# Two routed expert feed-forward layers with a top-eight attention between them

A Trainium2 kernel in Tile, and a series of changes to it. Each change is traced through the code, then its result is given.

Eight sequences are loaded as transposed columns for the gate logits and as row tiles `xin`; `stats`, `ready` and `normalise` turn the rows into layer-normed rows in `rows_d`, while `keep_rows` stores the residual in `out`. Two generators, `halves[0]` and `halves[1]`, sort each half's tokens into expert tiles of 256 slots, interleaved through the list `steps`. Each `ExpertTile` gathers its rows, runs its matmuls on TensorE and adds the weighted results into `out`. As sequences complete, `attention` and `finish` run between matmuls and pass their rows to the second FFN. Tile supplies the semaphores and the slots of each tag, and inside `tc.manual_schedule()` the written order is the order on each engine.

## The inputs

The reference program's inputs, by name, type and shape:

~~~text
L0_attn_x: float32 [8, 512, 256]
L0_attn_W_q: float32 [32, 256]
L0_attn_W_k: float32 [32, 256]
L0_attn_gain: float32 [256]
L0_attn_bias: float32 [256]
L0_attn_log_mix: float32 []
L0_attn_log_scale: float32 []
L0_ffn_gate_w: float32 [8, 256]
L0_ffn_w1: float32 [8, 512, 256]
L0_ffn_w2: float32 [8, 256, 512]
L0_ffn_w3: float32 [8, 512, 256]
~~~

## The kernel

This version passes the check below. Parts that the changes do not touch are left out, as marked.

~~~python
import math
from contextlib import ExitStack, nullcontext
import concourse.bass as bass
import concourse.tile as tile
from concourse import mybir
from concourse.masks import make_identity
from concourse._compat import with_exitstack
F32 = mybir.dt.float32
I32 = mybir.dt.int32
U32 = mybir.dt.uint32
AF = mybir.ActivationFunctionType
ALU = mybir.AluOpType
AX = mybir.AxisListType
PSUM = bass.MemoryType.PSUM
DRAM = bass.MemoryType.DRAM
P = 128
SLOTS = 256
PAD = SLOTS
EPS = 1e-5
NEG = -3.4028234663852886e38
HIT = 3.0e38
MASKED = -1.0e9
# ... lines 23 to 37 left out
):
    nc = tc.nc
    B, T, D = x.shape
    DH = wqT.shape[1]
    E = gwT.shape[1]
    KD = D // P
    FF = wexp.shape[1] // (3 * KD)
    KF = FF // P
    NC = T // P
    NJ = B * NC
    N = B * T
    NH = SLOTS // P
    def most_tiles(m):
        return (2 * m + E * (SLOTS - 1)) // SLOTS
    def least_full(m):
        return max((2 * m - E * (SLOTS - 1) + SLOTS - 1) // SLOTS, 0)
    NT = most_tiles(N)
    NG = NT * NH
    const = ctx.enter_context(tc.tile_pool(name="const", bufs=1))
    dram = ctx.enter_context(tc.tile_pool(name="dram", bufs=1, space=DRAM))
    wpool = ctx.enter_context(tc.tile_pool(name="wpool", bufs=3))
    work = ctx.enter_context(tc.tile_pool(name="work", bufs=2))
    small = ctx.enter_context(tc.tile_pool(name="small", bufs=4))
    route_pool = ctx.enter_context(tc.tile_pool(name="route", bufs=1))
    ps_h = ctx.enter_context(tc.tile_pool(name="ps_h", bufs=3, space=PSUM))
    ps_x = ctx.enter_context(tc.tile_pool(name="ps_x", bufs=1, space=PSUM))
    ps_y = ctx.enter_context(tc.tile_pool(name="ps_y", bufs=1, space=PSUM))
    ps_a = ctx.enter_context(tc.tile_pool(name="ps_a", bufs=3, space=PSUM))
    ident = const.tile([P, P], F32, tag="ident", name="ident")
    make_identity(nc, ident)
    ones = const.tile([P, P], F32, tag="ones", name="ones")
    nc.vector.memset(ones, 1.0)
    zeros = const.tile([P, D], F32, tag="zeros", name="zeros")
    nc.vector.memset(zeros, 0.0)
    before = const.tile([P, P], F32, tag="before", name="before")
    nc.gpsimd.affine_select(
        out=before, in_=ones, pattern=[[1, P]], compare_op=ALU.is_gt, fill=0.0, base=0, channel_multiplier=-1
    )
    def iota(name, shape, pattern, base=0, channel_multiplier=0):
        t = const.tile(shape, F32, tag=name, name=name)
        nc.gpsimd.iota(
            t, pattern=pattern, base=base, channel_multiplier=channel_multiplier, allow_small_or_imprecise_dtypes=True
        )
        return t
# ... lines 82 to 90 left out
    HALF = B // 2 * NC
    keep = const.tile([P, E, HALF], F32, tag="keep", name="keep")
    nc.vector.memset(keep, 1.0)
    nc.vector.memset(keep[:, :, 0:1], 0.0)
    gw_sb = const.tile([P, KD, E], F32, tag="gw_sb", name="gw_sb")
    nc.scalar.dma_start(gw_sb, gwT.rearrange("(k p) e -> p k e", p=P))
    gmean = const.tile([P, E], F32, tag="gmean", name="gmean")
    pgm = ps_a.tile([P, E], F32, tag="pa", name="pgm")
# ... lines 99 to 101 left out
    gwc = const.tile([P, KD, E], F32, tag="gwc", name="gwc")
    nc.vector.tensor_sub(gwc, gw_sb, gmean.unsqueeze(1).to_broadcast([P, KD, E]))
    wkq_sb = const.tile([P, KD, P // DH, DH], F32, tag="wkq_sb", name="wkq_sb")
    gain_sb = const.tile([P, D], F32, tag="gain_sb", name="gain_sb")
    bias_sb = const.tile([P, D], F32, tag="bias_sb", name="bias_sb")
    mix_in = const.tile([P, 1], F32, tag="mix_in", name="mix_in")
    scale_in = const.tile([P, 1], F32, tag="scale_in", name="scale_in")
    mix = const.tile([P, 1], F32, tag="mix", name="mix")
    rest = const.tile([P, 1], F32, tag="rest", name="rest")
    mix_gain = const.tile([P, D], F32, tag="mix_gain", name="mix_gain")
    scale = const.tile([P, 1], F32, tag="scale", name="scale")
    def load_parameters():
        for n in range(P // DH):
            nc.sync.dma_start(wkq_sb[:, :, n, :], (wqT if n % 2 else wkT).rearrange("(k p) h -> p k h", p=P))
        nc.sync.dma_start(gain_sb, gain.to_broadcast([P, D]))
        nc.sync.dma_start(bias_sb, bias.to_broadcast([P, D]))
        nc.sync.dma_start(mix_in, log_mix.to_broadcast([P, 1]))
        nc.sync.dma_start(scale_in, log_scale.to_broadcast([P, 1]))
    def derive_parameters():
        nc.scalar.activation(mix, mix_in, AF.Sigmoid)
        nc.vector.tensor_scalar(rest, mix, -1.0, 1.0, ALU.mult, ALU.add)
        nc.vector.tensor_scalar(mix_gain, gain_sb, mix, None, ALU.mult)
        sp_abs = const.tile([P, 1], F32, tag="sp_abs", name="sp_abs")
        nc.vector.scalar_tensor_tensor(sp_abs, scale_in, -1.0, scale_in, ALU.mult, ALU.min)
        sp_exp = const.tile([P, 1], F32, tag="sp_exp", name="sp_exp")
        nc.scalar.activation(sp_exp, sp_abs, AF.Exp)
        sp_log = const.tile([P, 1], F32, tag="sp_log", name="sp_log")
        nc.scalar.activation(sp_log, sp_exp, AF.Ln, bias=1.0)
        nc.vector.scalar_tensor_tensor(scale, scale_in, 0.0, sp_log, ALU.max, ALU.add)
        nc.vector.tensor_scalar(scale, scale, 0.01, None, ALU.add)
    first = []
    for i in range(2):
        t = const.tile([P, 2 * P], F32, tag=f"first{i}", name=f"first{i}")
        nc.vector.memset(t[:, P:], -MASKED)
        first.append(t)
    later = const.tile([P, P], F32, tag="later", name="later")
    nc.gpsimd.affine_select(
        out=later, in_=zeros[:, :P], pattern=[[-1, P]], compare_op=ALU.is_gt, fill=MASKED, base=0, channel_multiplier=1
    )
    queries = []
    for i in range(2):
        t = const.tile([P, T], F32, tag=f"queries{i}", name=f"queries{i}")
        nc.vector.memset(t, 0.0)
        queries.append(t)
    def moments(mv, src, chunks, name):
        stats = small.tile([P, NC, 6], F32, tag="stats", name=f"stats_{name}_{chunks[0]}")
        for c in chunks:
            nc.vector.bn_stats(stats[:, c, :], src[:, c, :])
            nc.vector.bn_aggr(mv[:, c, :], stats[:, c, :])
    def inverse_root(y, var, name):
        n = var.shape[-1]
        v = small.tile([P, n], F32, tag="ln_v", name=f"v_{name}")
        nc.vector.tensor_scalar(v, var, EPS, None, ALU.add)
        half = small.tile([P, n], I32, tag="ln_half", name=f"half_{name}")
        nc.vector.tensor_scalar(half, v.bitcast(I32), 1, None, ALU.logical_shift_right)
        guess = small.tile([P, n], I32, tag="ln_guess", name=f"guess_{name}")
        nc.vector.tensor_scalar(guess, half, -1.0, float(0x5F3759DF), ALU.mult, ALU.add)
        last = guess.bitcast(F32)
        for i in range(3):
            if i == 1:
                yield
            a = small.tile([P, n], F32, tag="ln_a", name=f"a{i}_{name}")
            nc.vector.scalar_tensor_tensor(a, last, -0.5, v, ALU.mult, ALU.mult)
            nc.vector.tensor_mul(a, a, last)
            z = y if i == 2 else small.tile([P, n], F32, tag=f"ln_y{i}", name=f"y{i}_{name}")
            nc.vector.scalar_tensor_tensor(z, a, 1.5, last, ALU.add, ALU.mult)
            last = z
    def normalised(src, mv, y, name):
        xn = work.tile([P, NC, D], F32, tag="xn", name=f"xn_{name}", bufs=3)
        for c in range(NC):
            nc.vector.tensor_scalar(
                xn[:, c, :], src[:, c, :], mv[:, c, 0:1], y[:, c : c + 1], ALU.subtract, ALU.mult
            )
        return xn
    def transposed(xn, name):
        xnT = work.tile([P, KD, T], F32, tag="xnT", name=f"xnT_{name}")
        for k in range(KD):
            pt = ps_a.tile([P, 512], F32, tag="pa", name=f"pt_{name}_{k}")
            for c in range(NC):
                nc.tensor.transpose(pt[:, c * P : (c + 1) * P], xn[:, c, k * P : (k + 1) * P], ident)
            nc.scalar.copy(xnT[:, k, :], pt[:, :T])
        return xnT
    class Ffn:
        def __init__(self, name, i):
            self.name, self.row_of = name, row_of[i]
            self.base = PAD + i * N
            def state(tag, shape):
                return const.tile(shape, F32, tag=f"{tag}_{name}", name=f"{tag}_{name}")
# ... lines 190 to 199 left out
            for t in (self.count, self.offset, self.table, self.owner, self.done):
                nc.gpsimd.memset(t, 0.0)
        def gates(self, b, columns):
            pg = ps_a.tile([P, NC, E], F32, tag="pa", name=f"pg_{self.name}_{b}")
            for c in range(NC):
                for k in range(KD):
                    nc.tensor.matmul(
                        pg[:, c, :],
                        lhsT=columns[:, k, c * P : (c + 1) * P],
                        rhs=gwc[:, k, :],
                        start=(k == 0),
                        stop=(k == KD - 1),
                    )
            nc.scalar.copy(self.logits[:, :, b * NC : (b + 1) * NC], pg.rearrange("p c e -> p e c"))
    rows_d = dram.tile([PAD + 2 * N, D], F32, tag="rows_d", name="rows_d")
    def clear_rows():
        for t in (rows_d, out):
            nc.sync.dma_start(
                t[:PAD, :].rearrange("(h p) d -> p h d", p=P), zeros.unsqueeze(1).to_broadcast([P, PAD // P, D])
            )
    def seq_rows(t, ffn, b):
        return t[ffn.base + b * T : ffn.base + (b + 1) * T, :].rearrange("(c p) d -> p c d", p=P)
    def ffn_begin(b, src, ffn):
        name = f"{ffn.name}_{b}"
        nc.sync.dma_start(seq_rows(out, ffn, b), src)
        mv = small.tile([P, NC, 2], F32, tag="mv", name=f"mv_{name}")
# ... lines 226 to 238 left out
    def route(ffn, s0, S, select, times=False, share=False):
        name = f"{ffn.name}_{s0}"
        J = S * NC
        ids = most_tiles((s0 + S) * T)
        ng = ids * NH
        js = slice(s0 * NC, s0 * NC + J)
        def rt(shape, tag, dt=F32):
            n = math.prod(shape[1:])
            room = route_pool.tile([P, sizes.setdefault(tag, n)], dt, tag=tag, name=f"{tag}_{name}")
            axes = "abc"[: len(shape) - 1]
            kinds = dict(zip(axes, shape[1:]))
            return room[:, :n].rearrange(f"p ({' '.join(axes)}) -> p {' '.join(axes)}", **kinds)
        def jb(t):
            return t.unsqueeze(1).to_broadcast([P, E, J])
        def eb(t):
            return t.unsqueeze(2).to_broadcast([P, E, J])
        def over_experts(dst, src, op):
            nc.vector.tensor_reduce(dst, src.rearrange("p e j -> p j e"), AX.X, op)
        def flat(t):
            return t.rearrange("p e j -> p (e j)")
# ... lines 259 to 281 left out
        yield
        if not times:
            yield
        pc = ps_a.tile([P, 2, E * J], F32, tag="pa", name=f"pc_{name}")
# ... lines 286 to 322 left out
        def by_expert(t):
            return t.rearrange("p s e -> p e s")
# ... lines 325 to 354 left out
        yield
        wts = rt([P, 2, J], "wts")
        den = rt([P, J], "den")
        nc.vector.tensor_scalar(den, e2, 1.0, None, ALU.add)
        nc.vector.reciprocal(den, den)
        nc.vector.tensor_scalar(wts[:, 0, :], den, 0.5, None, ALU.mult)
        nc.vector.tensor_mul(wts[:, 1, :], e2, wts[:, 0, :])
        yield
        def spread(t):
            return t.unsqueeze(3).to_broadcast([P, E, S, NC])
        by_seq = place.rearrange("p e (s c) -> p e s c", c=NC)
        dest = rt([P, E, S, NC], "dest")
# ... lines 367 to 387 left out
        if select.kind != "rest":
# ... lines 389 to 391 left out
            some = rt([P, E], "some")
            nc.vector.tensor_scalar(some, left_i, float(P if select.kind == "last" else SLOTS - 1), None, ALU.is_lt)
            partial = rt([P, E], "partial")
            nc.vector.tensor_add(partial, offs[:, :, S], tiles[:, S, :])
# ... lines 396 to 398 left out
            nc.vector.tensor_tensor(ffn.full, part_of, opened[:, S, E - 1 : E], ALU.is_lt)
            nc.vector.tensor_sub(ffn.full, ffn.full, ffn.part)
        yield
        pl = ps_a.tile([P, 2, ng], F32, tag="pa", name=f"pl_{name}")
        R = 4
        def chunks(t, r):
            return t.rearrange("p i j -> p (i j)")[:, r : r + R].unsqueeze(2)
        def multiply(r, in_lane, put):
            for q in range(R):
                nc.tensor.matmul(
                    pl, lhsT=in_lane[:, q, :], rhs=put[:, q, :, :ng], start=(r + q == 0), stop=(r + q == 2 * J - 1)
                )
        choice = select.choose()
        built = []
        for r in range(0, 2 * J, R):
            if len(built) > 1:
                multiply(*built.pop(0))
            in_lane = small.tile([P, R, P], F32, tag="in_lane", name=f"in_lane_{name}_{r}", bufs=3)
            nc.vector.tensor_tensor(
                in_lane, lane_of.unsqueeze(1).to_broadcast([P, R, P]), chunks(lane, r).to_broadcast([P, R, P]),
                ALU.is_equal,
            )
            in_group = small.tile([P, R, NG], F32, tag="in_group", name=f"in_group_{name}_{r}", bufs=2)
            nc.vector.tensor_tensor(
                in_group[:, :, :ng], group_of[:, :ng].unsqueeze(1).to_broadcast([P, R, ng]),
                chunks(group, r).to_broadcast([P, R, ng]), ALU.is_equal,
            )
            if not times:
                yield
                if built:
                    multiply(*built.pop(0))
            put = small.tile([P, R, 2, NG], F32, tag="put", name=f"put_{name}_{r}", bufs=3)
            (nc.gpsimd if times else nc.vector).tensor_mul(
                put[:, :, 0, :ng], in_group[:, :, :ng], chunks(value, r).to_broadcast([P, R, ng])
            )
            if share:
                for q in range(R):
                    w = wts.rearrange("p i j -> p (i j)")[:, r + q : r + q + 1]
                    nc.scalar.activation(put[:, q, 1, :ng], in_group[:, q, :ng], AF.Copy, scale=w)
            else:
                (nc.gpsimd if times else nc.vector).tensor_mul(put[:, :, 1, :ng], in_group[:, :, :ng], chunks(wts, r).to_broadcast([P, R, ng]))
            built.append((r, in_lane, put))
            next(choice, None)
            yield
        if not times:
            yield
        while built:
            multiply(*built.pop(0))
            if built:
                yield
        yield from choice
        yield
        known = ffn.table[:, :, :ids, :]
        nc.vector.tensor_add(known, known, pl.rearrange("p n (t h) -> p n t h", h=NH))
        yield
        yield from select.give(ids)
    class Select:
        def __init__(self, ffn, s0, p0, p1, kind, others=None):
            self.ffn, self.p0, self.take, self.kind = ffn, p0, p1 - p0, kind
            self.others, self.shared = others, NT - p0 if others else 0
            self.name = f"{ffn.name}_s{s0}"
            self.tokens = self.wslot = self.wrow = self.ends = None
        def rt(self, shape, tag):
            return route_pool.tile(shape, F32, tag=f"sel_{tag}", name=f"{tag}_{self.name}")
        def choose(self):
            ffn, take, name = self.ffn, self.take, self.name
            free = self.rt([P, 2], "free")
            nc.vector.tensor_scalar(free[:, 0:1], ffn.done, -1.0, 1.0, ALU.mult, ALU.add)
            if self.kind != "rest":
                nc.vector.tensor_mul(free[:, 0:1], free[:, 0:1], ffn.full)
            nc.vector.tensor_copy(free[:, 1:2], ffn.part if self.kind == "last" else ffn.done)
            yield
            pk = ps_a.tile([P, 2, 2], F32, tag="pa", name=f"pk_{name}")
            for i, lhsT in enumerate((before, ones)):
                nc.tensor.matmul(pk[:, i, :], lhsT=lhsT, rhs=free, start=True, stop=True)
            yield
            rank = self.rt([P, 2, 2], "rank")
            nc.vector.tensor_copy(rank, pk)
            spot = self.rt([P, 2], "spot")
            if self.kind == "last":
                nc.vector.tensor_add(spot[:, 0:1], rank[:, 0, 1:2], rank[:, 1, 0:1])
# ... lines 480 to 484 left out
                self.ends = const.tile([P, 2], I32, tag=f"ends_{name}", name=f"ends_{name}")
# ... lines 486 to 489 left out
            elif self.others:
                nc.vector.tensor_scalar(spot[:, 1:2], self.others.ffn.tiles, -float(self.p0), 0.0, ALU.add, ALU.max)
                nc.vector.tensor_add(spot[:, 0:1], rank[:, 0, 0:1], spot[:, 1:2])
            else:
                nc.vector.tensor_copy(spot[:, 0:1], rank[:, 0, 0:1])
            self.visit = self.rt([P, NT], "visit")
# ... lines 496 to 505 left out
            pw = ps_a.tile([P, NT], F32, tag="pa", name=f"pw_{name}")
            nc.tensor.matmul(pw[:, :take], lhsT=self.owners, rhs=self.visit[:, :take], start=True, stop=True)
            yield
            wrow = const.tile([P, take], I32, tag=f"wrow_{name}", name=f"wrow_{name}")
# ... lines 510 to 514 left out
        def give(self, ids):
            ffn, take, name = self.ffn, self.take, self.name
            pT = ps_a.tile([P, 2, NH, P], F32, tag="pa", name=f"pT_{name}")
# ... lines 518 to 524 left out
            po = ps_a.tile([P, 2, NH, take], F32, tag="pa", name=f"po_{name}")
# ... lines 526 to 531 left out
            tokens = const.tile([P, NH, take], I32, tag=f"tokens_{name}", name=f"tokens_{name}")
            wslot = const.tile([P, NH, take], F32, tag=f"wslot_{name}", name=f"wslot_{name}")
# ... lines 534 to 544 left out
    def gather(dst, table, index):
        nc.gpsimd.indirect_dma_start(
            out=dst,
            out_offset=None,
            in_=table,
            in_offset=bass.IndirectOffsetOnAxis(ap=index.bitcast(U32), axis=0),
        )
    class ExpertTile:
        def __init__(self, i, tokens, select, columns):
            self.name, self.i, self.routed, self.columns = f"{select.name}_{i}", i, select, columns
            self.rows_d, self.acc_d = (t[: select.ffn.base + tokens, :] for t in (rows_d, out))
            self.w = None
            self.place = lambda pool, shape, tag, name, **kw: pool.tile(shape, F32, tag=tag, name=name, **kw)
        def fetch_weights(self):
            i, w = self.i, self.place(wpool, [P, 3 * KD * FF], tag="w", name=f"w_{self.name}")
            row = nc.sync.value_load(self.routed.wrow[0:1, i : i + 1], min_val=0, max_val=(E - 1) * P)
            nc.sync.dma_start(w, wexp[bass.ds(row, P), :])
            self.w1 = w[:, : KD * FF].rearrange("p (k f) -> p k f", k=KD)
            self.w3 = w[:, KD * FF : 2 * KD * FF].rearrange("p (k f) -> p k f", k=KD)
            self.w2 = w[:, 2 * KD * FF :].rearrange("p (k d) -> p k d", k=KF)
            self.w = w
        def fetch_rows(self):
            self.rows = []
            for h, c in enumerate(self.columns):
                xr = self.place(wpool, [P, D], tag=f"xr{h}", name=f"xr{h}_{self.name}")
                gather(xr, self.rows_d, self.routed.tokens[:, c : c + 1])
                self.rows.append(xr)
        def turn(self):
            pt = self.place(ps_x, [P, KD, SLOTS], tag="px", name=f"ptx_{self.name}")
            for k in range(KD):
                for h, xr in enumerate(self.rows):
                    nc.tensor.transpose(pt[:, k, h * P : (h + 1) * P], xr[:, k * P : (k + 1) * P], ident)
            self.xT = self.place(work, [P, KD, SLOTS], tag="xT", name=f"xT_{self.name}")
            nc.vector.tensor_copy(self.xT, pt)
        def up(self, f, half=None):
            slots = slice(0, SLOTS) if half is None else slice(half * P, (half + 1) * P)
            if f == 0 and not half:
                self.g = self.place(work, [P, KF, SLOTS], tag="g", name=f"g_{self.name}")
# ... lines 583 to 595 left out
        def down(self, h):
            if h == 0:
                self.py = self.place(ps_y, [P, NH, D], tag="py", name=f"py_{self.name}")
            for f in range(KF):
                nc.tensor.matmul(
                    self.py[:, h, :],
                    lhsT=self.g[:, f, h * P : (h + 1) * P],
                    rhs=self.w2[:, f, :],
                    start=(f == 0),
                    stop=(f == KF - 1),
                )
        def put(self, h):
            c = slice(self.columns[h], self.columns[h] + 1)
            y = self.place(work, [P, D], tag=f"y{h}", name=f"y{h}_{self.name}", bufs=3)
            nc.scalar.activation(y, self.py[:, h, :], AF.Copy, scale=self.routed.wslot[:, c])
            add = nc.gpsimd.indirect_dma_start(
                out=self.acc_d,
                out_offset=bass.IndirectOffsetOnAxis(ap=self.routed.tokens[:, c].bitcast(U32), axis=0),
# ... lines 614 to 619 left out
    def attention(b, x1):
        mv = small.tile([P, NC, 2], F32, tag="mv", name=f"mv_at_{b}")
        moments(mv, x1, range(NC // 2), f"at_{b}")
        yield
        moments(mv, x1, range(NC // 2, NC), f"at_{b}")
        y = small.tile([P, NC], F32, tag="ln_y", name=f"y_at_{b}")
        yield
        yield from inverse_root(y, mv[:, :, 1], f"at_{b}")
        yield
        xn = normalised(x1, mv, y, f"at_{b}")
        own = work.tile([P, NC, D], F32, tag="own", name=f"own_{b}")
        nc.gpsimd.tensor_mul(own, xn, mix_gain.unsqueeze(1).to_broadcast([P, NC, D]))
        nc.gpsimd.tensor_add(own, own, bias_sb.unsqueeze(1).to_broadcast([P, NC, D]))
        yield
        yield
        xnT = transposed(xn, f"at_{b}")
        yield
        pq = ps_a.tile([P, 512], F32, tag="pa", name=f"pq_{b}")
# ... lines 638 to 642 left out
        kq = work.tile([P, T], F32, tag="kq", name=f"kq_{b}")
# ... lines 644 to 646 left out
        nc.scalar.activation(q[:DH], pq[DH : 2 * DH, :T], AF.Copy, scale=1.0 / math.sqrt(DH))
        nc.gpsimd.memset(q[:DH, 0:1], 0.0)
        after = work.tile([P, D], F32, tag="after", name=f"after_{b}")
        nc.gpsimd.tensor_add(after, xn[:, 1, :], xn[:, 2, :])
        for c in range(3, NC):
            nc.gpsimd.tensor_add(after, after, xn[:, c, :])
        yield
        sims, hits, scores, exs, exTs = {}, {}, {}, {}, {}
        def similar(c):
            W = (c + 1) * P
            rows = slice(c * P, W)
            psim = ps_a.tile([P, 512], F32, tag="pa", name=f"psim_{b}_{c}")
# ... lines 659 to 662 left out
            sim = work.tile([P, T], F32, tag="sim", name=f"sim_{b}_{c}")
# ... lines 664 to 669 left out
        def choose(c):
            W, sim = (c + 1) * P, sims[c]
            top = small.tile([P, 8], F32, tag="top", name=f"top_{b}_{c}")
            nc.vector.max(top, sim[:, :W])
            hit = work.tile([P, T], F32, tag="hit", name=f"hit_{b}_{c}")
            nc.vector.match_replace(hit[:, :W], top, sim[:, :W], HIT)
            nc.vector.tensor_scalar(hit[:, :W], hit[:, :W], HIT, MASKED, ALU.is_lt, ALU.mult)
            if c == 0:
                nc.vector.tensor_tensor(hit[:, :P], hit[:, :P], later, ALU.min)
            hits[c] = hit
        def score(c):
            W, hit = (c + 1) * P, hits[c]
            psc = ps_a.tile([P, 512], F32, tag="pa", name=f"psc_{b}_{c}")
            nc.tensor.matmul(psc[:, :W], lhsT=q[:, c * P : W], rhs=kq[:, :W], start=True, stop=True)
            sc = first[b % 2] if c == 0 else work.tile([P, W], F32, tag=f"sc{c}", name=f"sc_{b}_{c}")
            nmax = small.tile([P, 1], F32, tag=f"nmax{c}", name=f"nmax_{b}_{c}")
            nc.vector.tensor_tensor_reduce(
                sc[:, :W], hit[:, :W], psc[:, :W], -1.0, HIT, ALU.add, ALU.min, nmax
            )
            scores[c] = sc, nmax
        def exponential(c):
            W = max(c + 1, 2) * P
            sc, nmax = scores[c]
            ex = work.tile([P, T], F32, tag="ex", name=f"ex_{b}_{c}")
            tot = small.tile([P, 1], F32, tag=f"tot{c}", name=f"tot_{b}_{c}")
            nc.scalar.activation(ex[:, :W], sc[:, :W], AF.Exp, bias=nmax, scale=-1.0, accum_out=tot)
            exs[c] = ex, tot
        def turn(c):
            W = max(c + 1, 2) * P
            if c == 0:
                ex, tot = exs[c]
                nc.vector.scalar_tensor_tensor(tot, ex[:, P : P + 1], float(T - 2 * P), tot, ALU.mult, ALU.add)
            pt = ps_a.tile([P, 512], F32, tag="pa", name=f"pte_{b}_{c}")
            for s in range(W // P):
                nc.tensor.transpose(pt[:, s * P : (s + 1) * P], exs[c][0][:, s * P : (s + 1) * P], ident)
            exT = work.tile([P, T], F32, tag="exT", name=f"exT_{b}_{c}")
            nc.vector.tensor_scalar(exT[:, :W], pt[:, :W], 0.0, None, ALU.max)
            exTs[c] = exT
        def message(c):
            W = max(c + 1, 2) * P
            pm = ps_a.tile([P, 512], F32, tag="pa", name=f"pm_{b}_{c}")
            for s in range(W // P):
                nc.tensor.matmul(
                    pm[:, :D],
                    lhsT=exTs[c][:, s * P : (s + 1) * P],
                    rhs=after if c == 0 and s == 1 else xn[:, s, :],
                    start=(s == 0),
                    stop=(s == W // P - 1),
                )
            part = small.tile([P, 1], F32, tag="part", name=f"part_{b}_{c}")
            nc.vector.reciprocal(part, exs[c][1])
            nc.vector.tensor_scalar(part, part, 0.0, rest, ALU.max, ALU.mult)
            msg = work.tile([P, D], F32, tag="msg", name=f"msg_{b}_{c}")
            nc.vector.scalar_tensor_tensor(msg, pm[:, :D], part, gain_sb, ALU.mult, ALU.mult)
            nc.vector.tensor_add(own[:, c, :], own[:, c, :], msg)
        steps = (similar, choose, score, exponential, turn, None, message)
        for j in range(NC + len(steps) - 1):
            for lag in (1, 3, 6, 4, 2, 0):
                if 0 <= j - lag < NC:
                    steps[lag](j - lag)
            yield
        finishing.append((b, finish(b, x1, own)))
    def finish(b, x1, own):
        while place != KF - 1:
            yield
        nc.scalar.activation(own, own, AF.Gelu)
        yield
        yield
        while age < 6:
            yield
        for c in range(0, NC, 2):
            part = slice(c, c + 2)
            nc.vector.scalar_tensor_tensor(x1[:, part, :], own[:, part, :], scale, x1[:, part, :], ALU.mult, ALU.add)
            yield
        yield
        yield from ffn_begin(b, x1, second)
    first_ffn, second = Ffn("f1", 0), Ffn("f2", 1)
    AHEAD = 3
    HALF_B = B // 2
    FIRST = 4
    assert FIRST <= least_full(HALF_B * T)
    begin = Select(first_ffn, 0, 0, FIRST, "full")
    others = Select(first_ffn, HALF_B, FIRST, NT, "rest")
    def first_complete(n):
        return max(most_tiles(n * T), FIRST + E)
    EARLY = NT - HALF_B - 1
    routes, later_tiles = {}, []
    s0, p0 = 0, EARLY
    for s1, p1 in ((3, EARLY + 6), (5, EARLY + 14), (7, EARLY + 20), (B, 2 * NT)):
        assert s1 == B or p1 - NT <= least_full(s1 * T)
        select = Select(second, s0, p0, p1, "last" if s1 == B else "full", None if s0 else others)
        routes[s1] = (second, s0, s1 - s0, select)
        later_tiles += [ExpertTile(i, s1 * T, select, (i, p1 - p0 + i)) for i in range(p1 - p0)]
        s0, p0 = s1, p1
    tiles = [ExpertTile(i, HALF_B * T, begin, (i, FIRST + i)) for i in range(FIRST)]
    tiles += [ExpertTile(i, N, others, (i, NT - FIRST + i)) for i in range(EARLY - FIRST)]
    tiles += later_tiles
    room = FF * 3 // T
    columns = []
    for b in range(B):
        if b % room == 0:
            w = wpool.tile([P, 3 * KD * FF], F32, tag="w", name=f"columns_{b}")
        columns.append(
            w[:, b % room * KD * T : (b % room + 1) * KD * T].rearrange("p (k t) -> p k t", k=KD)
        )
    xin, mv_x, shifts = [], [], [None] * B
    for i in range(2):
        mv_x.append(small.tile([P, HALF_B * NC, 2], F32, tag="mv_x", name=f"mv_x_{i}", bufs=2))
    ON_DVE = range(HALF_B)
    def load(b):
        tag, bufs = ("xin", 4) if b < HALF_B else ("x1", 3) if b < B - 1 else ("own", 2)
        xb = work.tile([P, NC, D], F32, tag=tag, name=f"xin_{b}", bufs=bufs)
        nc.sync.dma_start(xb, x[b].rearrange("(c p) d -> p c d", p=P))
        xin.append(xb)
    def chunks_of(b):
        i = b % HALF_B * NC
        return slice(i, i + NC)
    def stats(b, chunks=range(NC)):
        mv = mv_x[b // HALF_B][:, chunks_of(b)]
        if b in ON_DVE:
            moments(mv, xin[b], chunks, f"x_{b}")
        else:
            for c in chunks:
                junk = small.tile([P, D], F32, tag="silu", name=f"junk_{b}_{c}")
                nc.scalar.activation(junk, xin[b][:, c, :], AF.Copy, scale=-1.0 / D, accum_out=mv[:, c, 0:1])
            for c in chunks:
                junk = small.tile([P, D], F32, tag="silu", name=f"squares_{b}_{c}")
                nc.scalar.activation(junk, xin[b][:, c, :], AF.Square, bias=mv[:, c, 0:1], accum_out=mv[:, c, 1:2])
    def keep_rows(b):
        nc.sync.dma_start(seq_rows(out, first_ffn, b), xin[b])
    def deviation(half):
        mv, y = mv_x[half], first_ffn.rstd[:, half * HALF_B * NC : (half + 1) * HALF_B * NC]
        if half:
            nc.vector.tensor_scalar(mv[:, :, 1], mv[:, :, 1], 1.0 / D, None, ALU.mult)
        yield from inverse_root(y, mv[:, :, 1], f"x_{half}")
        shift = small.tile([P, HALF_B * NC], F32, tag="shift", name=f"shift_{half}", bufs=2)
        nc.vector.scalar_tensor_tensor(shift, mv[:, :, 0], 1.0 if half else -1.0, y, ALU.mult, ALU.mult)
        shifts[half] = shift
    def normalise(b, chunks=range(NC)):
        shift = shifts[b // HALF_B][:, chunks_of(b)]
        if chunks[0] == 0:
            normal[b] = work.tile([P, NC, D], F32, tag="xn", name=f"xn_f1_{b}", bufs=3)
        xn = normal[b]
        for c in chunks:
            y = first_ffn.rstd[:, b * NC + c : b * NC + c + 1]
            nc.scalar.activation(xn[:, c, :], xin[b][:, c, :], AF.Identity, bias=shift[:, c : c + 1], scale=y)
        if chunks[-1] == NC - 1:
            nc.sync.dma_start(seq_rows(rows_d, first_ffn, b), xn)
    normal = {}
    def gates(b):
        first_ffn.gates(b, columns[b])
    halves = [
        route(first_ffn, 0, HALF_B, begin, times=True),
        route(first_ffn, HALF_B, HALF_B, others, times=True, share=True),
    ]
    def half(i):
        next(halves[i], None)
    def ready(half):
        for _ in deviation(half):
            pass
    def opening():
        for b in range(HALF_B, B):
            for c in range(0, NC, 2):
                normalise(b, (c, c + 1))
                yield
            keep_rows(b)
    steps = [
        [(gates, 0)],
        [(stats, 0), (gates, 1)],
        [(stats, 1), (gates, 2)],
        [(stats, 2), (gates, 3)],
        [(half, 0), (stats, 3), (gates, 4)],
        [(half, 0), (stats, 4)],
        [(half, 0), (stats, 5)],
        [(half, 0), (gates, 5)],
        [(ready, 0), (half, 0)],
        [(half, 0)],
        [(half, 0)],
        [(half, 0), (gates, 6)],
        [(half, 0), (normalise, 0)],
        [(half, 0), (gates, 7), (normalise, 1)],
        [(half, 0), (normalise, 2)],
        [(half, 0), (normalise, 3)],
        [(half, 0), (half, 1), (stats, 6)],
        [(half, 0), (half, 1)],
        [(half, 0), (half, 1), (stats, 7)],
        [(half, 0), (half, 1)],
        [(half, 0), (half, 1)],
        [(half, 0), (half, 1)],
        [(half, 0), (half, 1)],
        [(half, 0), (ready, 1), (half, 1)],
        [(half, 0), (half, 1)],
        [(half, 0), (half, 1)],
        [(half, 0), (half, 1)],
        [(half, 0), (half, 1)],
    ]
    with tc.manual_schedule():
        def load_columns(b):
            nc.sync.dma_start(columns[b].rearrange("p k t -> p (k t)"), xT[b].rearrange("p k t -> p (k t)"))
        for b in range(HALF_B):
            load_columns(b)
            if b:
                load(b - 1)
        load(HALF_B - 1)
        clear_rows()
        for b in range(HALF_B, B):
            load_columns(b)
            load(b)
        load_parameters()
        for step in steps:
            for f, b in step:
                f(b)
        for b in range(HALF_B):
            keep_rows(b)
        while halves[0].gi_frame is not None:
            if begin.wrow is not None and tiles[0].w is None:
                tiles[0].fetch_weights()
            half(0)
        derive_parameters()
    routing = [halves[1]]
    WAIT = 2
    waiting = []
    finishing = []
    ended = 0
    at = 0
    age = 6
    def begun():
        nonlocal age
        for b in range(B):
            while not waiting or waiting[0][0] > at:
                yield
            age = 0
            yield from attention(b, waiting.pop(0)[1])
    attending = begun()
    apart = const.tile([P, 1], F32, tag="apart", name="apart")
    def finish_on():
        nonlocal ended
        if finishing:
            b, steps = finishing[0]
            next(steps, None)
            if steps.gi_frame is None:
                finishing.pop(0)
                ended = b + 1
                if ended in routes:
                    routing.append(route(*routes[ended]))
    def route_on():
        if routing and next(routing[0], None) is None and routing[0].gi_frame is None:
            routing.pop(0)
    place = 0
    opening_on = opening()
    opened = False
    def side(i):
        nonlocal place, age, opened
        place, age = i, age + 1
        opened = next(opening_on, True)
        route_on()
        finish_on()
        next(attending, None)
    fetched = 0
    def fetch(last):
        nonlocal fetched
        while fetched < min(last + 1, len(tiles)) and tiles[fetched].routed.tokens is not None:
            if tiles[fetched].w is None:
                tiles[fetched].fetch_weights()
            tiles[fetched].fetch_rows()
            fetched += 1
    def complete_rows(k):
        nonlocal loaded
        while loaded < B and k + 1 >= first_complete(loaded + 1) and loaded < ended + 3:
            x1 = work.tile([P, NC, D], F32, tag="x1", name=f"x1_{loaded}", bufs=3)
            load = nc.sync.dma_start(x1, seq_rows(out, first_ffn, loaded))
            tc.add_to_no_dep_group("complete rows", load.ins)
            waiting.append((max(first_complete(loaded + 1) - 1 + WAIT, k + 1), x1))
            loaded += 1
    loaded = 0
    WHOLE = EARLY + (2 * N - E * P) // SLOTS
    SOME = EARLY + 2 * N // SLOTS
    HALVES = NT + (2 * N + E * (P - 1)) // SLOTS
    with tc.manual_schedule():
        fetch(AHEAD - 1)
        tiles[0].turn()
        for at, t in enumerate(tiles[:WHOLE]):
# ... lines 952 to 963 left out
            t.down(1)
            add = t.put(0)
            if fetched == at + AHEAD and tiles[fetched].routed.wrow is not None and tiles[fetched].w is None:
                tiles[at + AHEAD].fetch_weights()
            nc.gpsimd.memset(apart, 0.0)
            other = t.put(1)
            tc.declare_no_dep(other.ins, add.ins, reason="other rows")
            fetch(at + AHEAD)
# ... lines 972 to 978 left out
    BACK = {"w": 3, "xr0": 3, "xr1": 3, "xT": 2, "px": 1, "g": 2, "ph": 3, "silu": 4, "py": 1, "y0": 3, "y1": 3}
    def place(pool, shape, tag, name, **kw):
        known = rooms.setdefault(tag, [])
        if len(known) < BACK[tag]:
            known.append(pool.tile(shape, F32, tag=tag, name=name, **kw))
        else:
            known.append(known[-BACK[tag]])
        return known[-1]
    for t in tiles[WHOLE:]:
        t.place = place
    for i in range(BACK["y1"]):
        place(work, [P, D], tag="y1", name=f"y1_{i}", bufs=3)
    adds = {}
    def half_tile(at, h):
        t = tiles[at]
        with tc.manual_schedule():
# ... lines 995 to 1000 left out
            t.down(h)
            add = t.put(h)
            if h == 0:
                adds[at] = add
            else:
                tc.declare_no_dep(add.ins, adds[at].ins, reason="other rows")
    def from_here(at):
        if at == len(tiles):
            return
        with tc.If(ends[1] > at) if at >= SOME else nullcontext():
            half_tile(at, 0)
            if at < HALVES:
                with tc.If(ends[0] > at):
                    half_tile(at, 1)
            from_here(at + 1)
# ... lines 1016 to 1028 left out
):
# ... lines 1030 to 1032 left out
    def up(w):
        e, f, d = w.shape
        return np.asarray(w).transpose(0, 2, 1).reshape(e, d // P, P, f).transpose(0, 2, 1, 3).reshape(e * P, -1)
# ... lines 1036 to 1051 left out
    args = [
        nc.dram_tensor(k, a.shape, mybir.dt.from_np(a.dtype), kind="ExternalInput").ap() for k, a in arrays.items()
    ]
    args.append(nc.dram_tensor("out_0", (PAD + 2 * b * t, d), F32, kind="ExternalOutput").ap())
# ... lines 1056 to 1060 left out
~~~

## The check

Each version is built for the chip and then run in the instruction-level simulator with its race detector on. The run must end, and the outputs must be finite and agree with the reference within bounds. A version can fail by a data race (a PSUM bank conflict among them), a semaphore race, a deadlock, NaN or inf, wrong values, a read of memory that it has not written, or a refusal by the build. The simulator fills memory that was never written with NaN and refuses most reads of bytes that still belong to an earlier tile. Tile gives a tile its slot at its first write; tiles of one tag take their slots in the order in which the code first writes them, while other ready work may be reordered; a deadlock over slots is found when the kernel is built.

## Change 1, to the kernel above

~~~diff
--- before.py
+++ after.py
@@ -746,7 +746,7 @@
     first_ffn, second = Ffn("f1", 0), Ffn("f2", 1)
     AHEAD = 3
     HALF_B = B // 2
-    FIRST = 4
+    FIRST = 6
     assert FIRST <= least_full(HALF_B * T)
     begin = Select(first_ffn, 0, 0, FIRST, "full")
     others = Select(first_ffn, HALF_B, FIRST, NT, "rest")
@@ -777,7 +777,7 @@
         mv_x.append(small.tile([P, HALF_B * NC, 2], F32, tag="mv_x", name=f"mv_x_{i}", bufs=2))
     ON_DVE = range(HALF_B)
     def load(b):
-        tag, bufs = ("xin", 4) if b < HALF_B else ("x1", 3) if b < B - 1 else ("own", 2)
+        tag, bufs = ("x1", 3) if HALF_B <= b < B - 1 else ("xin", 4)
         xb = work.tile([P, NC, D], F32, tag=tag, name=f"xin_{b}", bufs=bufs)
         nc.sync.dma_start(xb, x[b].rearrange("(c p) d -> p c d", p=P))
         xin.append(xb)
@@ -879,7 +879,7 @@
         for step in steps:
             for f, b in step:
                 f(b)
-        for b in range(HALF_B):
+        for b in range(1, HALF_B):
             keep_rows(b)
         while halves[0].gi_frame is not None:
             if begin.wrow is not None and tiles[0].w is None:
~~~

`FIRST` rises from 4 to 6, `xin_7` moves from tag `own` to `xin`, and the `keep_rows` loop after `steps` starts at 1. Two things are to be checked: whether the rows of sequence 0 reach `out` before any expert tile adds to them, and whether `xin_7` can get a slot of tag `xin` at the place where its load is written.

`keep_rows(b)` is the line that stores `xin[b]` into the first FFN's rows of `out`. Its callers are the loop, now `for b in range(1, HALF_B):`, and `opening()` for `range(HALF_B, B)`, so it runs for sequences 1 to 7. `clear_rows()` fills only `t[:PAD, :]`, and sequence 0 begins at row `PAD`. Its `T` rows are therefore never stored before `put` adds to them, and a sum with unwritten NaN is NaN. `complete_rows` loads them into the first `x1`, `finish` adds `own` times `scale` to that, and `ffn_begin` stores the result as sequence 0 of the second FFN.

`xin_7` is the fifth tile of a tag with 4 slots. Its load waits on `nc.sync` for `xin_0`, whose readers are now `stats(0)` on VectorE and `normalise(0)` on ScalarE. Both need only loads written ahead of it, so the slot is granted and the build succeeds.

Every element of sequence 0's rows in `out` is then not finite. A chip would add to whatever `out` held and would lose `x[0]` as well.

Verdict: it produces NaN or inf.

Result: the version produced NaN or inf.

~~~text
NonfiniteError: out_0 has 131072 nan elements, 100%
~~~

## Change 2, to the kernel above

~~~diff
--- before.py
+++ after.py
@@ -777,7 +777,7 @@
         mv_x.append(small.tile([P, HALF_B * NC, 2], F32, tag="mv_x", name=f"mv_x_{i}", bufs=2))
     ON_DVE = range(HALF_B)
     def load(b):
-        tag, bufs = ("xin", 4) if b < HALF_B else ("x1", 3) if b < B - 1 else ("own", 2)
+        tag, bufs = ("x1", 3) if HALF_B <= b < B - 1 else ("xin", 4)
         xb = work.tile([P, NC, D], F32, tag=tag, name=f"xin_{b}", bufs=bufs)
         nc.sync.dma_start(xb, x[b].rearrange("(c p) d -> p c d", p=P))
         xin.append(xb)
@@ -846,18 +846,22 @@
         [(half, 0)],
         [(half, 0)],
         [(half, 0), (gates, 6)],
-        [(half, 0), (normalise, 0)],
+        [(half, 0), (keep_rows, 0), (normalise, 0), (load, B - 1)],
         [(half, 0), (gates, 7), (normalise, 1)],
         [(half, 0), (normalise, 2)],
         [(half, 0), (normalise, 3)],
-        [(half, 0), (half, 1), (stats, 6)],
-        [(half, 0), (half, 1)],
+        [(half, 0), (stats, 6)],
+        [(half, 0)],
         [(half, 0), (half, 1), (stats, 7)],
         [(half, 0), (half, 1)],
         [(half, 0), (half, 1)],
         [(half, 0), (half, 1)],
+        [(half, 0), (ready, 1), (half, 1)],
         [(half, 0), (half, 1)],
-        [(half, 0), (ready, 1), (half, 1)],
+        [(half, 0), (half, 1)],
+        [(half, 0), (half, 1)],
+        [(half, 0), (half, 1)],
+        [(half, 0), (half, 1), (ready, 1)],
         [(half, 0), (half, 1)],
         [(half, 0), (half, 1)],
         [(half, 0), (half, 1)],
@@ -874,12 +878,13 @@
         clear_rows()
         for b in range(HALF_B, B):
             load_columns(b)
-            load(b)
+            if b < B - 1:
+                load(b)
         load_parameters()
         for step in steps:
             for f, b in step:
                 f(b)
-        for b in range(HALF_B):
+        for b in range(1, HALF_B):
             keep_rows(b)
         while halves[0].gi_frame is not None:
             if begin.wrow is not None and tiles[0].w is None:
~~~

The last input tile moves to tag `xin`, its load and `keep_rows(0)` move into `steps`, and the `half(1)` and `ready(1)` entries are rearranged. Two things are to be checked: whether all reads of `xin_0` are written before `xin_7` takes its slot, and whether `mv_x_1` is scaled by `1.0 / D` exactly once before `first_ffn.rstd` and `shifts[1]` are used.

`xin_0` is read by `stats(0)`, `keep_rows(0)` and `normalise(0)`. The first stands in the second step, the other two stand ahead of `(load, B - 1)` in one step, and the closing loop starts at 1. No reader is written behind the load, so `xin_7` gets that slot, and `xin[7]` exists six steps before `(stats, 7)`.

`deviation(1)` multiplies `mv[:, :, 1]` by `1.0 / D` in place. For sequences 4 to 7 that column holds the sum of squares from `AF.Square`, so one call makes it a variance. `steps` now holds `(ready, 1)` twice: before the fifth `(half, 1)` and after the tenth. The second call divides the variance by `D` again. `inverse_root` then overwrites `first_ffn.rstd` with nearly the square root of `D` times the right value, a factor above 11 since `D` is at least 128, and `shifts[1]` is rebuilt from it.

`opening()` normalises sequences 4 to 7 after all of `steps`, so it reads the second values. `rows_d` receives rows many times too large, and the experts compute wrong outputs from them.

Verdict: it gives wrong values.

Result: the version gave wrong values.

~~~text
output 0 (8, 512, 256): relative error 4.006e+01 (under 2e-2 is asked for); farthest at (7, 302, 174): 419.54815673828125 for 1.592905044555664
~~~

## Change 3, to the kernel above

This one passes the check and is taken as given; some later changes start from it.

~~~diff
--- before.py
+++ after.py
@@ -746,7 +746,7 @@
     first_ffn, second = Ffn("f1", 0), Ffn("f2", 1)
     AHEAD = 3
     HALF_B = B // 2
-    FIRST = 4
+    FIRST = 6
     assert FIRST <= least_full(HALF_B * T)
     begin = Select(first_ffn, 0, 0, FIRST, "full")
     others = Select(first_ffn, HALF_B, FIRST, NT, "rest")
@@ -777,7 +777,7 @@
         mv_x.append(small.tile([P, HALF_B * NC, 2], F32, tag="mv_x", name=f"mv_x_{i}", bufs=2))
     ON_DVE = range(HALF_B)
     def load(b):
-        tag, bufs = ("xin", 4) if b < HALF_B else ("x1", 3) if b < B - 1 else ("own", 2)
+        tag, bufs = ("x1", 3) if HALF_B <= b < B - 1 else ("xin", 4)
         xb = work.tile([P, NC, D], F32, tag=tag, name=f"xin_{b}", bufs=bufs)
         nc.sync.dma_start(xb, x[b].rearrange("(c p) d -> p c d", p=P))
         xin.append(xb)
@@ -846,7 +846,7 @@
         [(half, 0)],
         [(half, 0)],
         [(half, 0), (gates, 6)],
-        [(half, 0), (normalise, 0)],
+        [(half, 0), (keep_rows, 0), (normalise, 0), (load, B - 1)],
         [(half, 0), (gates, 7), (normalise, 1)],
         [(half, 0), (normalise, 2)],
         [(half, 0), (normalise, 3)],
@@ -874,12 +874,13 @@
         clear_rows()
         for b in range(HALF_B, B):
             load_columns(b)
-            load(b)
+            if b < B - 1:
+                load(b)
         load_parameters()
         for step in steps:
             for f, b in step:
                 f(b)
-        for b in range(HALF_B):
+        for b in range(1, HALF_B):
             keep_rows(b)
         while halves[0].gi_frame is not None:
             if begin.wrow is not None and tiles[0].w is None:
~~~

## Change 4, on top of change 3

~~~diff
--- before.py
+++ after.py
@@ -746,7 +746,7 @@
     first_ffn, second = Ffn("f1", 0), Ffn("f2", 1)
     AHEAD = 3
     HALF_B = B // 2
-    FIRST = 6
+    FIRST = 4
     assert FIRST <= least_full(HALF_B * T)
     begin = Select(first_ffn, 0, 0, FIRST, "full")
     others = Select(first_ffn, HALF_B, FIRST, NT, "rest")
~~~

`FIRST` returns from 6 to 4, so `begin` selects four tiles and `others` selects the rest. Two things are to be checked: whether `others.tokens` and `others.wrow` exist by the time `fetch` must supply the fifth tile, and whether `first_complete` still holds each `complete_rows` load back until the last `put` into that sequence's rows.

`fetch` supplies a tile only if `tiles[fetched].routed.tokens is not None`, which is Python state set while `halves[1]` is advanced. With four tiles in `begin`, the fifth belongs to `others` and is first wanted by `fetch(at + AHEAD)` at `at` equal to 1. `steps` holds twelve `(half, 1)` entries and `route_on` adds one `next` per `side`. The passing kernel has the same `FIRST`, the same twelve entries and the same `route`; what differs from it here is only `load` and `keep_rows(0)`, neither of which advances a generator. So `others.tokens` and `others.wrow` exist in time.

`first_complete(n)` reads `FIRST` itself and becomes `max(most_tiles(n * T), 4 + E)`. `choose` takes full tiles in rank order. Where `begin` reaches past the first `most_tiles(n * T)` tiles, those it passed over are partial, at most one per expert, and `others` takes them within the next `E` places. The bound therefore covers every `put`.

`keep_rows(0)` and `normalise(0)` still precede `(load, B - 1)`, so `xin_7` gets the slot of `xin_0`.

Verdict: it passes the check.

Result: the version passed the check.

## Change 5, to the kernel above

~~~diff
--- before.py
+++ after.py
@@ -846,18 +846,21 @@
         [(half, 0)],
         [(half, 0)],
         [(half, 0), (gates, 6)],
-        [(half, 0), (normalise, 0)],
+        [(half, 0), (keep_rows, 0), (normalise, 0), (load, B - 1)],
         [(half, 0), (gates, 7), (normalise, 1)],
         [(half, 0), (normalise, 2)],
         [(half, 0), (normalise, 3)],
-        [(half, 0), (half, 1), (stats, 6)],
-        [(half, 0), (half, 1)],
+        [(half, 0), (stats, 6)],
+        [(half, 0)],
         [(half, 0), (half, 1), (stats, 7)],
         [(half, 0), (half, 1)],
         [(half, 0), (half, 1)],
         [(half, 0), (half, 1)],
+        [(half, 0), (ready, 1), (half, 1)],
         [(half, 0), (half, 1)],
-        [(half, 0), (ready, 1), (half, 1)],
+        [(half, 0), (half, 1)],
+        [(half, 0), (half, 1)],
+        [(half, 0), (half, 1)],
         [(half, 0), (half, 1)],
         [(half, 0), (half, 1)],
         [(half, 0), (half, 1)],
@@ -879,7 +882,7 @@
         for step in steps:
             for f, b in step:
                 f(b)
-        for b in range(HALF_B):
+        for b in range(1, HALF_B):
             keep_rows(b)
         while halves[0].gi_frame is not None:
             if begin.wrow is not None and tiles[0].w is None:
~~~

`keep_rows(0)` and a `load` of `B - 1` enter `steps`, the opening loop keeps its own `load`, and `half(1)` and `ready(1)` are rearranged. Two things are to be checked: whether the tiles named `xin_7` under tag `own` leave slots for themselves and `own_0`, and whether `ready(1)` comes after `stats(7)` and before `halves[1]` reads `first_ffn.rstd`.

`load(B - 1)` now runs twice, in the opening loop and in `steps`, both times under tag `own` with 2 slots. The first call appends `xin[7]`, which `stats(7)`, `normalise(7)` and `keep_rows(7)` read. The second appends `xin[8]`, which no line indexes; its only access is its own load, and it finds the second slot free. That slot is released when the load completes, so `own_0` can take it. `side` advances `opening_on` before `attending`. With `NC` equal to 4 the opening ends on its ninth call, while the last loop of `attention(0)` alone yields ten times, so `xin[7]` has had its last read written before `own_1` is.

`(stats, 7)` stands with the first `(half, 1)`, and `(ready, 1)` stands ahead of the fifth. In the passing kernel seven `(half, 1)` calls precede `ready(1)`, so none of the first seven reads the second half of `first_ffn.rstd`. Here only four precede it, and it appears once, so `mv_x_1` is complete and is scaled once.

`keep_rows(0)` also runs once, in `steps`, as the closing loop starts at 1.

Verdict: it passes the check.

Result: the version passed the check.

## Change 6, on top of change 3

~~~diff
--- before.py
+++ after.py
@@ -436,7 +436,7 @@
                     w = wts.rearrange("p i j -> p (i j)")[:, r + q : r + q + 1]
                     nc.scalar.activation(put[:, q, 1, :ng], in_group[:, q, :ng], AF.Copy, scale=w)
             else:
-                (nc.gpsimd if times else nc.vector).tensor_mul(put[:, :, 1, :ng], in_group[:, :, :ng], chunks(wts, r).to_broadcast([P, R, ng]))
+                nc.vector.tensor_mul(put[:, :, 1, :ng], in_group[:, :, :ng], chunks(wts, r).to_broadcast([P, R, ng]))
             built.append((r, in_lane, put))
             next(choice, None)
             yield
@@ -775,7 +775,7 @@
     xin, mv_x, shifts = [], [], [None] * B
     for i in range(2):
         mv_x.append(small.tile([P, HALF_B * NC, 2], F32, tag="mv_x", name=f"mv_x_{i}", bufs=2))
-    ON_DVE = range(HALF_B)
+    ON_DVE = (0, 1, B - 2, B - 1)
     def load(b):
         tag, bufs = ("x1", 3) if HALF_B <= b < B - 1 else ("xin", 4)
         xb = work.tile([P, NC, D], F32, tag=tag, name=f"xin_{b}", bufs=bufs)
~~~

The product of `in_group` and `wts` in `route` always runs on VectorE when `share` is off, and `ON_DVE` becomes sequences 0, 1, `B - 2` and `B - 1`. Two things are to be checked: whether every column of each `mv_x` tile has the sign and scale that `deviation` assumes for its half, and whether `multiply` reads `put` only after both engines' writes.

`stats(b)` chooses its form by `if b in ON_DVE`. The VectorE form leaves mean and variance; the ScalarE form, with `scale=-1.0 / D` and `AF.Square`, leaves the negated mean and an undivided sum of squares. `deviation` chooses by half: half 0 takes column 1 as it stands and multiplies by -1.0, half 1 first scales column 1 by `1.0 / D` and multiplies by 1.0. With `ON_DVE = (0, 1, B - 2, B - 1)` sequences 2 and 3 are ScalarE sums in half 0, and 6 and 7 are VectorE moments in half 1.

For sequences 6 and 7 the variance is divided by `D` once too often, so `first_ffn.rstd` is nearly the square root of `D` too large, and `shift` is plus mean times `y` instead of minus. For 2 and 3 `rstd` is too small by that factor and the sign is wrong too. `normalise` writes such rows into `rows_d`.

In `halves[0]`, `put` has GpSimd writing `put[:, :, 0, :ng]` and VectorE writing `put[:, :, 1, :ng]`; Tile makes the matmul in `multiply` wait for both. The products are ordered, but four sequences carry wrong values.

Verdict: it gives wrong values.

Result: the version gave wrong values.

~~~text
output 0 (8, 512, 256): relative error 3.700e+01 (under 2e-2 is asked for); farthest at (7, 135, 150): -520.8831176757812 for -1.5138808488845825
~~~

## Change 7, on top of change 5

~~~diff
--- before.py
+++ after.py
@@ -777,7 +777,7 @@
         mv_x.append(small.tile([P, HALF_B * NC, 2], F32, tag="mv_x", name=f"mv_x_{i}", bufs=2))
     ON_DVE = range(HALF_B)
     def load(b):
-        tag, bufs = ("xin", 4) if b < HALF_B else ("x1", 3) if b < B - 1 else ("own", 2)
+        tag, bufs = ("x1", 3) if HALF_B <= b < B - 1 else ("xin", 4)
         xb = work.tile([P, NC, D], F32, tag=tag, name=f"xin_{b}", bufs=bufs)
         nc.sync.dma_start(xb, x[b].rearrange("(c p) d -> p c d", p=P))
         xin.append(xb)
@@ -877,7 +877,8 @@
         clear_rows()
         for b in range(HALF_B, B):
             load_columns(b)
-            load(b)
+            if b < B - 1:
+                load(b)
         load_parameters()
         for step in steps:
             for f, b in step:
~~~

The last input tile moves from tag `own` to `xin`, and the opening loop stops loading it, leaving the `load` in `steps`. Two things are to be checked: whether `normalise(0)`, `keep_rows(0)` and every other reader of `xin_0` precede the load that takes its slot, and whether `xin[7]` is appended and filled before `stats(7)` and `ready(1)` depend on it.

`stats(0)` is in the second step. The step `[(half, 0), (keep_rows, 0), (normalise, 0), (load, B - 1)]` writes the other two reads of `xin_0` ahead of the load, and the closing loop starts at 1. `xin_7` is the fifth tile of a tag with 4 slots and waits for `xin_0` alone. The store of `keep_rows(0)` is ahead of it on `nc.sync`, and the ScalarE work of `normalise(0)` needs `xin_0` and `ready(0)`, four steps earlier. Nothing behind the load is needed to release the slot.

With `if b < B - 1` the list `xin` has seven entries before `steps`, so this load appends `xin[7]`. `(stats, 7)` comes six steps later, together with the first `(half, 1)`, and Tile makes its ScalarE reads wait for the DMA. `(ready, 1)` appears once, ahead of the fifth `(half, 1)`, so all four sequences of `mv_x_1` are filled and scaled once. The passing kernel makes seven such calls before `ready(1)`, so the first four do not read the second half of `rstd`.

Tag `own` now serves `attention` alone, with both slots.

Verdict: it passes the check.

Result: the version passed the check.

## Change 8, on top of change 3

~~~diff
--- before.py
+++ after.py
@@ -880,7 +880,7 @@
         for step in steps:
             for f, b in step:
                 f(b)
-        for b in range(1, HALF_B):
+        for b in range(HALF_B):
             keep_rows(b)
         while halves[0].gi_frame is not None:
             if begin.wrow is not None and tiles[0].w is None:
~~~

The `keep_rows` loop after `steps` starts again at sequence 0, while `steps` keeps its own `keep_rows(0)`. Two things are to be checked: whether every read of `xin_0` is written before `load(B - 1)` takes a slot of tag `xin` for `xin_7`, and whether every store to sequence 0's rows of `out` lands before the first `put` adds there.

`xin_0` is now read by `stats(0)`, by `keep_rows(0)` and `normalise(0)` in `steps`, and once more by `keep_rows(0)` in the loop after `steps`. Tag `xin` has 4 slots, filled by `xin_0` to `xin_3`, and `load(B - 1)` asks for a fifth tile. A slot is released only after all its readers. Sequences 0 to 3 each have a `keep_rows` store in that closing loop, so none of the four slots is free before it.

Load and stores are all `nc.sync.dma_start` inside `tc.manual_schedule()`, with the load written first. The Trainium skill's "DMA: Bandwidth & Descriptors" states that a semaphore wait is held by the issuing sequencer before dispatch, so the stores cannot pass a waiting load. The circle is closed: the load needs one of 4 slots, each slot needs its `keep_rows` store, and every store stands behind the load.

Both stores of sequence 0's rows carry the same `x[0]` and are written ahead of the first `put`, so that order is sound. It is never exercised, because the build finds no slot for `xin_7`.

Verdict: it deadlocks.

Result: the version deadlocked.

~~~text
DeadlockException: Deadlock detected!
Tile xin_7_448 (needed by I-449, InstDMACopy from kernel.py::782) is waiting for a slot of tag 'xin' of pool 'work' (bufs=4); all of that tag's slots are held by xin_0_184, xin_1_187, xin_2_190, xin_3_192.
If the tiles on a line above must be live at the same time, raise bufs= for their tag or give some of them another tag.
  line 1057, in kernel: with tile.TileContext(nc) as tc:
~~~
